# Start-up synchronisation of the Scalar engine in the `mix` phase

A Trainium2 kernel in raw Bass, reviewed for correctness before it was run.

## The reference

~~~python
import numpy as np
import jax
import jax.numpy as jnp
def _softmax(x, axis=-1):
    return jax.nn.softmax(x, axis=axis)
def _gelu(x):
    return jax.nn.gelu(x, approximate=True)
def _silu(x):
    return jax.nn.silu(x)
def _sigmoid(x):
    return jax.nn.sigmoid(x)
def _layernorm(x, axis=-1, eps=1e-05):
    m = jnp.mean(x, axis=axis, keepdims=True)
    v = jnp.var(x, axis=axis, keepdims=True)
    return (x - m) / jnp.sqrt(v + eps)
def _scatter_add(tgt, idx, src, axis=0):
    return tgt.at[idx].add(src)
def _segment_sum(src, seg, n):
    return jax.ops.segment_sum(src, seg, n)
kernel_name = 'mk_seq_preln_d2_jaxref_r8_9edeec'
def setup_inputs(seed: int=0):
    np.random.seed(seed)
    _w = jnp.asarray
    def _L0_attn_setup():
        import jax, jax.numpy as jnp
        import numpy as np
        B, T, D_MODEL = (2, 64, 128)
        D_INNER, D_HEAD, D_CONV = (256, 64, 4)
        N_HEADS, D_STATE = (32, 32)
        DT_MIN, DT_MAX, K_MAX, EPS = (0.0001, 0.1, 0.5, 1e-08)
        def _forward(x, W_in, dw_weight, dw_bias, W_bc, W_out, skip, A_log, dt_bias):
            Bsz, Tlen, D = x.shape
            DI, K = dw_weight.shape
            H, N = A_log.shape
            DH = DI // H
            proj = jnp.einsum('btd,od->bto', x, W_in)
            gate = proj[..., :DI]
            value_raw = proj[..., DI:2 * DI]
            params = proj[..., 2 * DI:].reshape(Bsz, Tlen, H, 2)
            xp = jnp.pad(value_raw, ((0, 0), (K - 1, 0), (0, 0)))
            conv = dw_bias + sum((xp[:, k:k + Tlen, :] * dw_weight[:, k] for k in range(K)))
            value = jax.nn.silu(conv)
            dt = jnp.clip(jax.nn.softplus(params[..., 0] + dt_bias), DT_MIN, DT_MAX)
            kd = K_MAX * jax.nn.sigmoid(params[..., 1])
            A = jnp.exp(A_log)
            bc = jnp.einsum('bti,oi->bto', value, W_bc).reshape(Bsz, Tlen, H, 4, N)
            bc = bc / (jnp.sqrt(jnp.sum(bc * bc, axis=-1, keepdims=True)) + EPS)
            Bz, Bx, Cz, Cx = (bc[..., 0, :], bc[..., 1, :], bc[..., 2, :], bc[..., 3, :])
            u = value.reshape(Bsz, Tlen, H, DH)
            def step(carry, inp):
                z, s = carry
                u_t, dt_t, k_t, Bz_t, Bx_t, Cz_t, Cx_t = inp
                dtE = dt_t[:, :, None, None]
                S = 1.0 / (1.0 + dt_t[..., None] * k_t[..., None] + (dt_t * dt_t)[..., None] * A)
                z = S[..., None] * (z - dtE * A[None, :, :, None] * s + dtE * (Bz_t[..., None] * u_t[:, :, None, :]))
                s = s + dtE * z + dtE * (Bx_t[..., None] * u_t[:, :, None, :])
                y = jnp.einsum('bhn,bhnd->bhd', Cz_t, z) + jnp.einsum('bhn,bhnd->bhd', Cx_t, s)
                return ((z, s), y)
            tm = lambda a: jnp.moveaxis(a, 1, 0)
            init = (jnp.zeros((Bsz, H, N, DH), x.dtype), jnp.zeros((Bsz, H, N, DH), x.dtype))
            _, ys = jax.lax.scan(step, init, (tm(u), tm(dt), tm(kd), tm(Bz), tm(Bx), tm(Cz), tm(Cx)))
            y = jnp.moveaxis(ys, 0, 1).reshape(Bsz, Tlen, DI)
            y = (y + skip * value) * jax.nn.silu(gate)
            return jnp.einsum('bti,oi->bto', y, W_out)
        key = jax.random.key(seed)
        ks = jax.random.split(key, 8)
        n = lambda k, sh, s=1.0: jax.random.normal(k, sh, jnp.float32) * s
        return {'x': n(ks[0], (B, T, D_MODEL)), 'W_in': n(ks[1], (2 * D_INNER + N_HEADS * 2, D_MODEL), D_MODEL ** (-0.5)), 'dw_weight': n(ks[2], (D_INNER, D_CONV), D_CONV ** (-0.5)), 'dw_bias': n(ks[3], (D_INNER,), 0.1), 'W_bc': n(ks[4], (N_HEADS * 4 * D_STATE, D_INNER), D_INNER ** (-0.5)), 'W_out': n(ks[5], (D_MODEL, D_INNER), D_INNER ** (-0.5)), 'skip': jnp.ones((D_INNER,), jnp.float32), 'A_log': n(ks[6], (N_HEADS, D_STATE), 0.5), 'dt_bias': n(ks[7], (N_HEADS,), 0.5)}
    _L0_attn_in = _L0_attn_setup()
    def _L0_ffn_setup():
        import jax, jax.numpy as jnp
        import numpy as np
        D_IN, D_HID = (128, 512)
        def _ternary(key, shape):
            return jax.random.randint(key, shape, -1, 2).astype(jnp.float32)
        def _tlin(x, w, s):
            return jnp.einsum('bsi,oi->bso', x, w) * s
        key = jax.random.key(seed)
        ks = jax.random.split(key, 12)
        inv = lambda fan: 1.0 / np.sqrt(fan).astype(np.float32)
        return {'x': jax.random.normal(ks[0], (4, 256, D_IN), dtype=jnp.float32), 'w1_w': _ternary(ks[1], (D_HID, D_IN)), 'w1_s': jax.random.uniform(ks[2], (D_HID,), dtype=jnp.float32) * inv(D_IN), 'w2_w': _ternary(ks[3], (D_HID, D_IN)), 'w2_s': jax.random.uniform(ks[4], (D_HID,), dtype=jnp.float32) * inv(D_IN), 'h1_w': _ternary(ks[5], (D_HID, D_HID)), 'h1_s': jax.random.uniform(ks[6], (D_HID,), dtype=jnp.float32) * inv(D_HID), 'h2_w': _ternary(ks[7], (D_HID, D_HID)), 'h2_s': jax.random.uniform(ks[8], (D_HID,), dtype=jnp.float32) * inv(D_HID), 'w3_w': _ternary(ks[9], (D_IN, D_HID)), 'w3_s': jax.random.uniform(ks[10], (D_IN,), dtype=jnp.float32) * inv(D_HID)}
    _L0_ffn_in = _L0_ffn_setup()
    def _L1_attn_setup():
        import jax, jax.numpy as jnp
        import numpy as np
        DIM = 128
        HEADS = 16
        DIM_HEAD = 64
        DIM_INNER = HEADS * DIM_HEAD
        SCALE = DIM_HEAD ** (-0.5)
        def rmsnorm(x, w):
            eps = jnp.asarray(jnp.finfo(x.dtype).eps, x.dtype)
            var = jnp.mean(jnp.square(x), axis=-1, keepdims=True)
            return x * jax.lax.rsqrt(var + eps) * w
        key = jax.random.key(seed)
        ks = jax.random.split(key, 6)
        tokens = jax.random.normal(ks[0], (2, 256, DIM), dtype=jnp.float32)
        norm_w = jnp.ones((DIM,), dtype=jnp.float32)
        Wq = jax.random.normal(ks[1], (DIM, DIM_INNER), dtype=jnp.float32) * 0.02
        Wkv = jax.random.normal(ks[2], (DIM, 2 * DIM_INNER), dtype=jnp.float32) * 0.02
        Wout = jax.random.normal(ks[3], (DIM_INNER, DIM), dtype=jnp.float32) * 0.02
        Wg = jax.random.normal(ks[4], (DIM, HEADS), dtype=jnp.float32) * 0.02
        return {'tokens': tokens, 'norm_w': norm_w, 'Wq': Wq, 'Wkv': Wkv, 'Wout': Wout, 'Wg': Wg}
    _L1_attn_in = _L1_attn_setup()
    def _L1_ffn_setup():
        import jax, jax.numpy as jnp
        import numpy as np
        D_IN, D_HID = (128, 512)
        def _ternary(key, shape):
            return jax.random.randint(key, shape, -1, 2).astype(jnp.float32)
        def _tlin(x, w, s):
            return jnp.einsum('bsi,oi->bso', x, w) * s
        key = jax.random.key(seed)
        ks = jax.random.split(key, 12)
        inv = lambda fan: 1.0 / np.sqrt(fan).astype(np.float32)
        return {'x': jax.random.normal(ks[0], (4, 256, D_IN), dtype=jnp.float32), 'w1_w': _ternary(ks[1], (D_HID, D_IN)), 'w1_s': jax.random.uniform(ks[2], (D_HID,), dtype=jnp.float32) * inv(D_IN), 'w2_w': _ternary(ks[3], (D_HID, D_IN)), 'w2_s': jax.random.uniform(ks[4], (D_HID,), dtype=jnp.float32) * inv(D_IN), 'h1_w': _ternary(ks[5], (D_HID, D_HID)), 'h1_s': jax.random.uniform(ks[6], (D_HID,), dtype=jnp.float32) * inv(D_HID), 'h2_w': _ternary(ks[7], (D_HID, D_HID)), 'h2_s': jax.random.uniform(ks[8], (D_HID,), dtype=jnp.float32) * inv(D_HID), 'w3_w': _ternary(ks[9], (D_IN, D_HID)), 'w3_s': jax.random.uniform(ks[10], (D_IN,), dtype=jnp.float32) * inv(D_HID)}
    _L1_ffn_in = _L1_ffn_setup()
    _d = {'L0_attn_x': _L0_attn_in['x'], 'L0_attn_W_in': _L0_attn_in['W_in'], 'L0_attn_dw_weight': _L0_attn_in['dw_weight'], 'L0_attn_dw_bias': _L0_attn_in['dw_bias'], 'L0_attn_W_bc': _L0_attn_in['W_bc'], 'L0_attn_W_out': _L0_attn_in['W_out'], 'L0_attn_skip': _L0_attn_in['skip'], 'L0_attn_A_log': _L0_attn_in['A_log'], 'L0_attn_dt_bias': _L0_attn_in['dt_bias'], 'L0_ffn_w1_w': _L0_ffn_in['w1_w'], 'L0_ffn_w1_s': _L0_ffn_in['w1_s'], 'L0_ffn_w2_w': _L0_ffn_in['w2_w'], 'L0_ffn_w2_s': _L0_ffn_in['w2_s'], 'L0_ffn_h1_w': _L0_ffn_in['h1_w'], 'L0_ffn_h1_s': _L0_ffn_in['h1_s'], 'L0_ffn_h2_w': _L0_ffn_in['h2_w'], 'L0_ffn_h2_s': _L0_ffn_in['h2_s'], 'L0_ffn_w3_w': _L0_ffn_in['w3_w'], 'L0_ffn_w3_s': _L0_ffn_in['w3_s'], 'L1_attn_norm_w': _L1_attn_in['norm_w'], 'L1_attn_Wq': _L1_attn_in['Wq'], 'L1_attn_Wkv': _L1_attn_in['Wkv'], 'L1_attn_Wout': _L1_attn_in['Wout'], 'L1_attn_Wg': _L1_attn_in['Wg'], 'L1_ffn_w1_w': _L1_ffn_in['w1_w'], 'L1_ffn_w1_s': _L1_ffn_in['w1_s'], 'L1_ffn_w2_w': _L1_ffn_in['w2_w'], 'L1_ffn_w2_s': _L1_ffn_in['w2_s'], 'L1_ffn_h1_w': _L1_ffn_in['h1_w'], 'L1_ffn_h1_s': _L1_ffn_in['h1_s'], 'L1_ffn_h2_w': _L1_ffn_in['h2_w'], 'L1_ffn_h2_s': _L1_ffn_in['h2_s'], 'L1_ffn_w3_w': _L1_ffn_in['w3_w'], 'L1_ffn_w3_s': _L1_ffn_in['w3_s']}
    _x0 = _d['L0_attn_x']
    _d['L0_attn_x'] = jax.random.normal(jax.random.fold_in(jax.random.key(seed), 1), (4, 512, 128), dtype=_x0.dtype)
    del _x0
    return _d
def reference(L0_attn_x, L0_attn_W_in, L0_attn_dw_weight, L0_attn_dw_bias, L0_attn_W_bc, L0_attn_W_out, L0_attn_skip, L0_attn_A_log, L0_attn_dt_bias, L0_ffn_w1_w, L0_ffn_w1_s, L0_ffn_w2_w, L0_ffn_w2_s, L0_ffn_h1_w, L0_ffn_h1_s, L0_ffn_h2_w, L0_ffn_h2_s, L0_ffn_w3_w, L0_ffn_w3_s, L1_attn_norm_w, L1_attn_Wq, L1_attn_Wkv, L1_attn_Wout, L1_attn_Wg, L1_ffn_w1_w, L1_ffn_w1_s, L1_ffn_w2_w, L1_ffn_w2_s, L1_ffn_h1_w, L1_ffn_h1_s, L1_ffn_h2_w, L1_ffn_h2_s, L1_ffn_w3_w, L1_ffn_w3_s):
    def _L0_attn_ref(x, W_in, dw_weight, dw_bias, W_bc, W_out, skip, A_log, dt_bias):
        import jax, jax.numpy as jnp
        import numpy as np
        B, T, D_MODEL = (2, 64, 128)
        D_INNER, D_HEAD, D_CONV = (256, 64, 4)
        N_HEADS, D_STATE = (32, 32)
        DT_MIN, DT_MAX, K_MAX, EPS = (0.0001, 0.1, 0.5, 1e-08)
        def _forward(x, W_in, dw_weight, dw_bias, W_bc, W_out, skip, A_log, dt_bias):
            Bsz, Tlen, D = x.shape
            DI, K = dw_weight.shape
            H, N = A_log.shape
            DH = DI // H
            proj = jnp.einsum('btd,od->bto', x, W_in)
            gate = proj[..., :DI]
            value_raw = proj[..., DI:2 * DI]
            params = proj[..., 2 * DI:].reshape(Bsz, Tlen, H, 2)
            xp = jnp.pad(value_raw, ((0, 0), (K - 1, 0), (0, 0)))
            conv = dw_bias + sum((xp[:, k:k + Tlen, :] * dw_weight[:, k] for k in range(K)))
            value = jax.nn.silu(conv)
            dt = jnp.clip(jax.nn.softplus(params[..., 0] + dt_bias), DT_MIN, DT_MAX)
            kd = K_MAX * jax.nn.sigmoid(params[..., 1])
            A = jnp.exp(A_log)
            bc = jnp.einsum('bti,oi->bto', value, W_bc).reshape(Bsz, Tlen, H, 4, N)
            bc = bc / (jnp.sqrt(jnp.sum(bc * bc, axis=-1, keepdims=True)) + EPS)
            Bz, Bx, Cz, Cx = (bc[..., 0, :], bc[..., 1, :], bc[..., 2, :], bc[..., 3, :])
            u = value.reshape(Bsz, Tlen, H, DH)
            def step(carry, inp):
                z, s = carry
                u_t, dt_t, k_t, Bz_t, Bx_t, Cz_t, Cx_t = inp
                dtE = dt_t[:, :, None, None]
                S = 1.0 / (1.0 + dt_t[..., None] * k_t[..., None] + (dt_t * dt_t)[..., None] * A)
                z = S[..., None] * (z - dtE * A[None, :, :, None] * s + dtE * (Bz_t[..., None] * u_t[:, :, None, :]))
                s = s + dtE * z + dtE * (Bx_t[..., None] * u_t[:, :, None, :])
                y = jnp.einsum('bhn,bhnd->bhd', Cz_t, z) + jnp.einsum('bhn,bhnd->bhd', Cx_t, s)
                return ((z, s), y)
            tm = lambda a: jnp.moveaxis(a, 1, 0)
            init = (jnp.zeros((Bsz, H, N, DH), x.dtype), jnp.zeros((Bsz, H, N, DH), x.dtype))
            _, ys = jax.lax.scan(step, init, (tm(u), tm(dt), tm(kd), tm(Bz), tm(Bx), tm(Cz), tm(Cx)))
            y = jnp.moveaxis(ys, 0, 1).reshape(Bsz, Tlen, DI)
            y = (y + skip * value) * jax.nn.silu(gate)
            return jnp.einsum('bti,oi->bto', y, W_out)
        return _forward(x, W_in, dw_weight, dw_bias, W_bc, W_out, skip, A_log, dt_bias)
    def _L0_ffn_ref(x, w1_w, w1_s, w2_w, w2_s, h1_w, h1_s, h2_w, h2_s, w3_w, w3_s):
        import jax, jax.numpy as jnp
        import numpy as np
        D_IN, D_HID = (128, 512)
        def _ternary(key, shape):
            return jax.random.randint(key, shape, -1, 2).astype(jnp.float32)
        def _tlin(x, w, s):
            return jnp.einsum('bsi,oi->bso', x, w) * s
        h = jax.nn.silu(_tlin(x, w1_w, w1_s)) * _tlin(x, w2_w, w2_s)
        h = jax.nn.gelu(_tlin(h, h1_w, h1_s), approximate=False)
        h = jax.nn.gelu(_tlin(h, h2_w, h2_s), approximate=False)
        return _tlin(h, w3_w, w3_s)
    def _L1_attn_ref(tokens, norm_w, Wq, Wkv, Wout, Wg):
        import jax, jax.numpy as jnp
        import numpy as np
        DIM = 128
        HEADS = 16
        DIM_HEAD = 64
        DIM_INNER = HEADS * DIM_HEAD
        SCALE = DIM_HEAD ** (-0.5)
        def rmsnorm(x, w):
            eps = jnp.asarray(jnp.finfo(x.dtype).eps, x.dtype)
            var = jnp.mean(jnp.square(x), axis=-1, keepdims=True)
            return x * jax.lax.rsqrt(var + eps) * w
        b, n, _ = tokens.shape
        x = rmsnorm(tokens, norm_w)
        q = x @ Wq
        kv = x @ Wkv
        k, v = jnp.split(kv, 2, axis=-1)
        def split_heads(t):
            return t.reshape(b, n, HEADS, DIM_HEAD).transpose(0, 2, 1, 3)
        q, k, v = map(split_heads, (q, k, v))
        sim = jnp.einsum('bhid,bhjd->bhij', q, k) * SCALE
        causal_mask = jnp.triu(jnp.ones((n, n), dtype=bool), k=1)
        sim = jnp.where(causal_mask, jnp.asarray(-jnp.finfo(sim.dtype).max, sim.dtype), sim)
        attn = jax.nn.softmax(sim, axis=-1)
        out = jnp.einsum('bhij,bhjd->bhid', attn, v)
        gates = jax.nn.sigmoid(x @ Wg)
        gates = gates.transpose(0, 2, 1)[..., None]
        out = gates * out
        out = out.transpose(0, 2, 1, 3).reshape(b, n, DIM_INNER)
        return out @ Wout
    def _L1_ffn_ref(x, w1_w, w1_s, w2_w, w2_s, h1_w, h1_s, h2_w, h2_s, w3_w, w3_s):
        import jax, jax.numpy as jnp
        import numpy as np
        D_IN, D_HID = (128, 512)
        def _ternary(key, shape):
            return jax.random.randint(key, shape, -1, 2).astype(jnp.float32)
        def _tlin(x, w, s):
            return jnp.einsum('bsi,oi->bso', x, w) * s
        h = jax.nn.silu(_tlin(x, w1_w, w1_s)) * _tlin(x, w2_w, w2_s)
        h = jax.nn.gelu(_tlin(h, h1_w, h1_s), approximate=False)
        h = jax.nn.gelu(_tlin(h, h2_w, h2_s), approximate=False)
        return _tlin(h, w3_w, w3_s)
    x = L0_attn_x
    x = x + _L0_attn_ref(_layernorm(x, axis=-1), L0_attn_W_in, L0_attn_dw_weight, L0_attn_dw_bias, L0_attn_W_bc, L0_attn_W_out, L0_attn_skip, L0_attn_A_log, L0_attn_dt_bias)
    x = x + _L0_ffn_ref(_layernorm(x, axis=-1), L0_ffn_w1_w, L0_ffn_w1_s, L0_ffn_w2_w, L0_ffn_w2_s, L0_ffn_h1_w, L0_ffn_h1_s, L0_ffn_h2_w, L0_ffn_h2_s, L0_ffn_w3_w, L0_ffn_w3_s)
    x = x + _L1_attn_ref(_layernorm(x, axis=-1), L1_attn_norm_w, L1_attn_Wq, L1_attn_Wkv, L1_attn_Wout, L1_attn_Wg)
    x = x + _L1_ffn_ref(_layernorm(x, axis=-1), L1_ffn_w1_w, L1_ffn_w1_s, L1_ffn_w2_w, L1_ffn_w2_s, L1_ffn_h1_w, L1_ffn_h1_s, L1_ffn_h2_w, L1_ffn_h2_s, L1_ffn_w3_w, L1_ffn_w3_s)
    return x
_drawn_inputs = setup_inputs
def setup_inputs(seed=0):
    import zlib
    import numpy as np
    out = dict(_drawn_inputs(seed))
    spreads = {'L0_attn_skip': (1.0, 0.2), 'L1_attn_norm_w': (1.0, 0.2)}
    factors = {}
    for name, (base, spread) in spreads.items():
        noise = np.random.default_rng([zlib.crc32(name.encode()), seed]).standard_normal(out[name].shape)
        drawn = base * np.exp(spread * noise) if base else spread * noise
        out[name] = jnp.asarray(drawn.astype(out[name].dtype))
    for name, factor in factors.items():
        out[name] = (out[name] * factor).astype(out[name].dtype)
    return out
~~~

## The kernel before

This version deadlocked:

~~~text
DeadlockException: Deadlock detected!
simulate(): machine quiescent with 45 timeline(s) still parked — deadlock:
  core 0 I-2531: parked on SemWait { wait: SyncWait { sync_type: semaphore, id: 140, ant_name: Some("mx_ent_ready"), wait_mode: sem_ge_imm, wait_value: Some(6), wait_reg: None }, receive_overhead_ns: 0 }
  core 0 I-2930: parked on DeviceAcquire { device: Engine { engine: PE, component: WAIT_STAGE }, role: OTHER, parts: DeviceParts { mask: 65535, mode: 0 } }
  core 0 I-2930: parked on SemWait { wait: SyncWait { sync_type: semaphore, id: 141, ant_name: Some("mx_ent"), wait_mode: sem_ge_imm, wait_value: Some(1), wait_reg: None }, receive_overhead_ns: 29 }
  core 0 I-2931: parked on DeviceAcquire { device: Engine { engine: PE, component: WAIT_STAGE }, role: OTHER, parts: DeviceParts { mask: 65535, mode: 0 } }
  core 0 I-2932: parked on DeviceAcquire { device: Engine { engine: PE, component: WAIT_STAGE }, role: OTHER, parts: DeviceParts { mask: 65535, mode: 0 } }
  core 0 I-2933: parked on DeviceAcquire { device: Engine { engine: PE, component: WAIT_STAGE }, role: OTHER, parts: DeviceParts { mask: 65535, mode: 0 } }
  core 0 I-2934: parked on DeviceAcquire { device: Engine { engine: PE, component: WAIT_STAGE }, role: OTHER, parts: DeviceParts { mask: 65535, mode: 0 } }
  core 0 I-2935: parked on DeviceAcquire { device: Engine { engine: PE, component: WAIT_STAGE }, role: OTHER, parts: DeviceParts { mask: 65535, mode: 0 } }
[cut]
~~~

Parts that the change does not touch are left out, as marked.

~~~python
from contextlib import ExitStack
import concourse.bass as bass
from concourse import mybir
F32 = mybir.dt.float32
ACT = mybir.ActivationFunctionType
ALU = mybir.AluOpType
AX = mybir.AxisListType
P = 128
B, T, D = 4, 512, 128
TOK = B * T
TILES = TOK // P
TPB = T // P
DI, H, N, KC = 256, 32, 32, 4
DH = DI // H
G4 = 4
HG = H // G4
HN = G4 * N
REC = 4 * HN
STEPS = 8
RINGX = 3
NBLK = P // STEPS
PREPARED = list(range(7, TILES * HG, HG))
RPRE = 2
HID = 512
HEADS, DHEAD = 16, 64
INNER = HEADS * DHEAD
DT_MIN, DT_MAX, K_MAX, NORM_EPS, LN_EPS = 1e-4, 0.1, 0.5, 1e-8, 1e-5
RMS_EPS = 1.1920928955078125e-07
MASKED = -1e30
class Kernel:
    def __init__(self, nc, ctx, debug):
        self.nc = nc
        self.debug = debug
        self.banks = ctx.enter_context(nc.psum_tensor("banks", [P, 8, 512], F32))
        self.bank = [self.banks[:, i] for i in range(8)]
        self.x = ctx.enter_context(nc.sbuf_tensor("x", [P, TILES, D], F32))
        self.ident = ctx.enter_context(nc.sbuf_tensor("ident", [P, P], F32))
        self.ffn_loaded = [nc.alloc_semaphore(f"ffn_loaded{n}") for n in range(2)]
        self.att_loaded = nc.alloc_semaphore("att_loaded")
def tools(nc, ctx):
# ... lines 41 to 46 left out
    def sb(name, *shape):
        return ctx.enter_context(nc.sbuf_tensor(name, list(shape), F32))
    def sem(name):
        sems.append(nc.alloc_semaphore(name))
# ... lines 51 to 55 left out
def front(k, m, ins, scratch):
    nc = k.nc
    with ExitStack() as ctx:
        sb, sem = tools(nc, ctx)
        PAD = KC - 1
        PCOL = 2 * H
        BIG = 1e18
# ... lines 63 to 91 left out
        AB = sb("AB", PCOL, H, N)
        A = sb("A", P, HN)
        C = sb("C", P, 2, STEPS, HN)
        X = sb("X", P, RINGX * STEPS, REC)
# ... lines 96 to 110 left out
        BC_LOADS = (10, 12, 13, 14)
# ... lines 112 to 114 left out
        DKB = k.bank[4:6]
        LFB, LPB = k.bank[6], k.bank[7]
        ABB = [k.bank[0], k.bank[1], k.bank[2]]
        PFB = [k.bank[4], k.bank[5]]
        BGB = [k.bank[6], k.bank[7]]
        GB, LGB = k.bank[4:6], k.bank[2:4]
        T2 = k.bank[0][:].rearrange("p (r c n) -> p r c n", r=2, c=2)
        BETA = k.bank[1][:].rearrange("p (h t) -> p h t", t=P)
        SLOTS = RINGX * STEPS
# ... lines 124 to 529 left out
def mix(k, m, ins, scratch, weights):
    nc = k.nc
    EARLY = TILES - TPB
    UNITS = TILES * HG
    PAIRS = UNITS // 2
    RL, RB, RC, RQ = 3, 3, 2, 4
    LEAD = 4
    DIAG = P + DH
    linked = [t for t in range(TILES) if t % TPB != TPB - 1]
    LINKS = len(linked)
    with ExitStack() as ctx:
# ... lines 541 to 572 left out
        s = {n: sem("mx_" + n) for n in (
            "own", "bcp", "eps", "mean", "var", "std", "rstd", "row",
            "o_loaded", "bc", "sq", "ss", "root", "rn", "scaled", "prod", "bt", "ca", "ct", "tp", "qk", "s",
            "pm", "masked", "uz", "hz_clear", "yg", "gs", "tk", "hT", "turned", "hz", "yg_done", "out", "oc", "x", "ygc",
            "ent_ready", "ent", "pick")}
        loaded = [sem(f"mx_tl{r}") for r in range(RL)]
# ... lines 579 to 585 left out
        TP, SE, SO, YG = k.bank[0], k.bank[1], k.bank[2], k.bank[3]
        SPARE = [TP, SE, SO]
        block = ctx.enter_context(nc.Block())
        def carried(t):
            return t % TPB != 0
        def passes_on(t):
            return t % TPB != TPB - 1
        def links(t, f):
            return 2 * linked.index(t) + f
        psi = scratch["psi"].rearrange("(g c) t f -> c t g f", g=HG)
        span = scratch["psi"].rearrange("(g c) t f -> c g (t f)", g=HG)[:, :, 2 * HN:2 * HN + P * REC].rearrange(
            "c g (t f) -> c t g f", f=REC)
        det = scratch["det"].rearrange("c t (g f) -> c t g f", g=HG)
        @block.sync
        def _(sp):
            for n in range(PAIRS):
                t, r = n // 4, n % RL
                g = slice(2 * (n % 4), 2 * (n % 4) + 2)
                if n == RL - 1:
                    sp.dma_start(w_out[:], ins["w_out"].rearrange("(c p) d -> p c d", p=P)).then_inc(s["o_loaded"], 16)
                    sp.dma_start(skip[:], ins["skip"].rearrange("(c p) -> p c", p=P), allow_slow_non_contiguous=True
                                 ).then_inc(s["o_loaded"], 16)
                    sp.wait_ge(s["ent_ready"], LINKS // 2)
                if n >= RL:
                    sp.wait_ge(s["prod"], 2 * (n - RL) + 2)
                    sp.wait_ge(s["ct"], 2 * (n - RL) + 2)
                sp.dma_start(rec[:, r, :, 0:4].rearrange("p g c n -> p g (c n)"), span[t, :, g]).then_inc(loaded[r], 16)
                sp.dma_start(rec[:, r, :, 4:8].rearrange("p g c n -> p g (c n)"), psi[t, 1:P + 1, g]).then_inc(loaded[r], 16)
                sp.dma_start(dd[:, r], det[t, :, g]).then_inc(dd_loaded[r], 16)
                if 2 * n + 5 in PREPARED:
                    e = PREPARED.index(2 * n + 5)
                    if e >= 2:
                        sp.wait_ge(s["bcp"], e - 1)
                    sp.dma_start(back[:, e % 2], scratch["bcs"][e]).then_inc(back_loaded[e % 2], 16)
            sp.wait_ge(s["bc"], projected(UNITS))
            load_ffn(sp, m, weights, k.ffn_loaded[0])
            sp.wait_ge(k.ffn_loaded[0], FFN_LOADS)
        @block.tensor
        def _(pe):
            def project(q):
                if q in PREPARED:
                    return
                if q >= 4:
                    pe.wait_ge(s["prod"], q - 3)
                project_unit(pe, m, q, k.bank[4 + q % 4][:]).then_inc(s["bc"], 1)
            def turn_both(q):
                pe.wait_ge(s["ct"], q + 1)
                pe.wait_ge(s["bt"], q + 1)
                if q >= 1:
                    pe.wait_ge(s["qk"], q)
                if q >= 10 and q % 4 == 2:
                    t, f, j = split(q - 7)
                    if passes_on(t):
                        pe.wait_ge(s["hz"], 2 * (links(t, f) + 1))
                    if f == 1:
                        pe.wait_ge(s["oc"], t + 1)
                for pair in range(2):
                    pe.transpose(TP[:, pair * P:(pair + 1) * P],
                                 ct[:, q % RC, 2 * pair:2 * pair + 2].rearrange("p i n -> p (i n)"), k.ident[:])
                for pair in range(2):
                    mm = pe.transpose(TP[:, (2 + pair) * P:(3 + pair) * P], bp[:, q // 2 % RB, 0, q % 2, 2 * pair:2 * pair + 2].rearrange("p l n -> p (l n)"),
                                      k.ident[:])
                mm.then_inc(s["tp"], 1)
            def scores(q):
                pe.wait_ge(s["qk"], q + 1)
                if q >= 2:
                    pe.wait_ge(s["pm"], q // 2 * 2)
                for pair in range(2):
                    for l in range(2):
                        lane = slice(64 * l, 64 * l + 64)
                        mm = pe.matmul((SE, SO)[l][:, (q % 2 * 2 + pair) * P:(q % 2 * 2 + pair + 1) * P], qk[lane, q % RQ, 1, pair],
                                       qk[lane, q % RQ, 0, pair])
                mm.then_inc(s["s"], 1)
            def outputs(q):
                t, f, j = split(q)
                pe.wait_ge(s["masked"], q // 2 + 1)
                if j == 0:
                    pe.wait_ge(s["uz"], 2 * t + 3)
                    if q > 0:
                        pe.wait_ge(s["ygc"], q // 4)
                    if carried(t):
                        pe.wait_ge(s["hz"], 2 * (links(t - 1, f) + 1))
                for i in range(4):
                    row = slice(32 * i, 32 * i + 32)
                    mm = pe.matmul(YG[row, 0:2 * N + P], uz[:, t % 2, f, P * j + 32 * i:P * j + 32 * i + 32], bp[:, q // 2 % RB, :, q % 2, i],
                                   start=(j == 0), stop=(j == 3 and not carried(t)))
                if carried(t):
                    for i in range(4):
                        row = slice(32 * i, 32 * i + 32)
                        mm = pe.matmul(YG[row, 2 * N:2 * N + P], hz[:, f, P * j + 32 * i:P * j + 32 * i + 32], qk[:, q % RQ, 0, i // 2],
                                       start=False, stop=(j == 3))
                if j == 1:
                    if q == 1:
                        pe.wait_ge(s["own"], 2)
                    for i in range(4):
                        row = slice(32 * i, 32 * i + 32)
                        mm = pe.matmul(YG[row, 2 * N:2 * N + P], own[:, f, row], m["valueT"][:, f, t * P:(t + 1) * P],
                                       start=False, stop=False)
                mm.then_inc(s["yg"], 1)
            def expand(n):
                for q in range(2):
                    for f in range(2):
                        for i in range(4):
                            mm = pe.matmul(SPARE[n % 3][32 * i:32 * i + 32, (2 * q + f) * P:(2 * q + f + 1) * P],
                                           pick[:, f, linked[2 * n + q]],
                                           m["phi"][:, i // 2, :, (i % 2) * 2 * N:(i % 2 + 1) * 2 * N])
                mm.then_inc(s["ent_ready"], 1)
            def turn_state(t, f):
                pe.wait_ge(s["hT"], links(t, f) + 1)
                pe.transpose(TP[:, 0:P], hT[:, f].rearrange("p a n -> p (a n)"), k.ident[:]).then_inc(s["turned"], 1)
            def project_out(t):
                pe.wait_ge(s["yg_done"], 2 * t + 2)
                if t == 0:
                    pe.wait_ge(s["o_loaded"], 32)
                for f in range(2):
                    mm = pe.matmul(TP[:, P:2 * P], yg[:, t % 2, f], w_out[:, f], start=(f == 0), stop=(f == 1))
                mm.then_inc(s["out"], 1)
            pe.sem_inc(s["bc"], 4)
            pe.wait_ge(s["pick"], 2)
            for n in range(LINKS // 2):
                if n >= 3:
                    pe.wait_ge(s["ent"], n - 2)
                expand(n)
            pe.wait_ge(s["ent"], LINKS // 2)
            for p in range(2 - LEAD, PAIRS + 2):
                if 0 <= p < PAIRS:
                    scores(2 * p)
                    scores(2 * p + 1)
                for u in range(2):
                    if 0 <= p + 1 < PAIRS:
                        turn_both(2 * p + 2 + u)
                    if 2 <= p + LEAD < PAIRS:
                        project(2 * (p + LEAD) + u)
                if p >= 3 and p % 2 == 1:
                    t, f, j = split(2 * (p - 2))
                    pe.wait_ge(s["qk"], min(2 * p + 4, UNITS))
                    if passes_on(t):
                        turn_state(t, f)
                    if f == 1:
                        project_out(t)
                if 0 <= p < PAIRS:
                    outputs(2 * p)
                    outputs(2 * p + 1)
        @block.scalar
        def _(act):
            def square(g):
                q = 2 * g + 1
                if q in PREPARED:
                    e = PREPARED.index(q)
                    act.wait_ge(back_loaded[e % 2], 16 * (e // 2 + 1))
                    act.wait_ge(s["prod"], q - 3)
                    act.copy(k.bank[4 + q % 4][:], back[:, e % 2]).then_inc(s["bcp"], 1)
                    act.wait_ge(s["bcp"], e + 1)
                act.wait_ge(s["bc"], projected(2 * g + 2))
                if g >= 1:
                    act.wait_ge(s["ss"], g)
                act.activation(sq[:], k.banks[:, 4 + 2 * (g % 2):6 + 2 * (g % 2)], ACT.Square).then_inc(s["sq"], 1)
            def root(g):
                act.wait_ge(s["ss"], g + 1)
                if g >= 2:
                    act.wait_ge(s["rn"], 2 * (g - 2) + 1)
                act.activation(nr[:, g % 2], ss[:, g % 2], ACT.Sqrt).then_inc(s["root"], 1)
            def copy_qk(q):
                act.wait_ge(s["tp"], q + 1)
                if q >= RQ:
                    act.wait_ge(s["yg"], q - RQ + 1)
                act.copy(qk[:, q % RQ].rearrange("p a b t -> p (a b t)"), TP[:]).then_inc(s["qk"], 1)
            def copy_scores(p):
                act.wait_ge(s["s"], 2 * p + 2)
                if p >= RB:
                    act.wait_ge(s["yg"], 2 * (p - RB) + 2)
                for l in range(2):
                    act.copy(bp[:, p % RB, 1:].rearrange("p b u (a l) t -> p l (u a) b t", l=2)[:, l],
                             (SE, SO)[l][:].rearrange("p (a b t) -> p a b t", a=4, b=2)).then_inc(s["pm"], 1)
            def take(n):
                act.wait_ge(s["yg"], 4 * n + 4)
                if n >= 2:
                    act.wait_ge(s["yg_done"], n - 1)
                    t, f = divmod(n - 2, 2)
                    if passes_on(t):
                        act.wait_ge(s["gs"], links(t, f) + 1)
                act.copy(ygc[:, n % 2], YG[:, 0:2 * N + P]).then_inc(s["ygc"], 1)
            def spread_state(t, f):
                act.wait_ge(s["turned"], links(t, f) + 1)
                act.wait_ge(s["hz_clear"], 1)
                act.wait_ge(s["yg"], HG * t + 4 * f + 4)
                for l in range(2):
                    lane = slice(64 * l, 64 * l + 64)
                    src = TP[lane, 0:P].rearrange("p (a l j d) -> p a l j d", a=2, l=2, j=4)[:, :, l]
                    dst = hz[lane, f].rearrange("p (j e) -> p j e", e=DIAG)[:, :, 0:P].rearrange(
                        "p j (a l e) -> p l a j e", a=2, l=2)[:, l, :, :, 0:DH]
                    act.copy(dst, src).then_inc(s["hz"], 1)
            def moments(t):
                act.wait_ge(s["x"], t + 1)
                act.activation(junk[:], k.x[:, t], ACT.Copy, scale=-1.0 / D, accum_out=nmean[:, t:t + 1]).then_inc(s["mean"], 1)
                act.wait_ge(s["mean"], t + 1)
                act.activation(junk[:], k.x[:, t], ACT.Square, bias=nmean[:, t:t + 1],
                               accum_out=var[:, t:t + 1]).then_inc(s["var"], 1)
            def deviation(b):
                own = slice(b * TPB, (b + 1) * TPB)
                act.wait_ge(s["eps"], 1)
                act.wait_ge(s["var"], TPB * (b + 1))
                act.activation(std[:, own], var[:, own], ACT.Sqrt, scale=1.0 / D, bias=eps[:, 0:1]).then_inc(s["std"], 1)
            act.wait_ge(s["hz_clear"], 1)
            act.sem_inc(s["sq"], 1)
            root(0)
            square(1)
            for n in range(LINKS // 2):
                act.wait_ge(s["ent_ready"], n + 1)
                act.copy(ent[:, 2 * n:2 * n + 2].rearrange("p t f c -> p (t f c)"), SPARE[n % 3][:]).then_inc(s["ent"], 1)
            root(1)
            act.wait_ge(s["o_loaded"], 32)
            for f in range(2):
                act.mul(own[:, f], k.ident[:], skip[:, f:f + 1]).then_inc(s["own"], 1)
            for p in range(2 - LEAD, PAIRS + 2):
                if 0 <= p < PAIRS:
                    copy_scores(p)
                if 2 <= p + LEAD - 1 < PAIRS:
                    root(p + LEAD - 1)
                if 0 <= p + 1 < PAIRS:
                    copy_qk(2 * p + 2)
                    copy_qk(2 * p + 3)
                if p >= 3 and p % 2 == 1:
                    t, f, j = split(2 * (p - 2))
                    if f == 1:
                        act.wait_ge(s["out"], t + 1)
                    if passes_on(t):
                        spread_state(t, f)
                    if f == 1:
                        if t > 0:
                            act.wait_ge(s["x"], t)
                        act.copy(oc[:], TP[:, P:2 * P]).then_inc(s["oc"], 1)
                if 2 <= p + LEAD < PAIRS:
                    square(p + LEAD)
                if 0 <= p < PAIRS and p % 2 == 1:
                    take(p // 2)
                b, i = divmod(p - 20, 16)
                if 0 <= b < B - 1:
                    if i < TPB:
                        moments(b * TPB + i)
                    elif i == TPB:
                        deviation(b)
        @block.vector
        def _(dve):
            def reduce(g):
                dve.wait_ge(s["sq"], g + 1)
                if g >= 2:
                    dve.wait_ge(s["root"], g - 1)
                dve.tensor_reduce(ss[:, g % 2].rearrange("p u a -> p (u a)"), sq[:].rearrange("p u (a n) -> p (u a) n", n=N),
                                  AX.X, ALU.add).then_inc(s["ss"], 1)
            def scale(g):
                t, f, j = split(2 * g)
                hg = 4 * f + j
                b = g % 2
                dve.wait_ge(s["root"], g + 1)
                dve.scalar_tensor_tensor(out=rn[:, 0], in0=nr[:, b], scalar=NORM_EPS, in1=m["W"][:, t, hg:hg + 2],
                                         op0=ALU.add, op1=ALU.mult).then_inc(s["rn"], 1)
                dve.wait_ge(s["rn"], 2 * g + 1)
                dve.reciprocal(rn[:, 1], rn[:, 0]).then_inc(s["rn"], 1)
                dve.wait_ge(s["bc"], projected(2 * g + 2))
                if fetched(2 * g + 2):
                    dve.wait_ge(s["bcp"], fetched(2 * g + 2))
                dve.wait_ge(s["rn"], 2 * g + 2)
                bank = k.banks[:, 4 + 2 * b:6 + 2 * b].rearrange("p u (a n) -> p (u a) n", n=N)
                dve.tensor_tensor(bank, bank, rn[:, 1].rearrange("p u a -> p (u a)").unsqueeze(2).broadcast_to([P, 32, N]),
                                  ALU.mult).then_inc(s["scaled"], 1)
            def products(q):
                n = q // 2
                if q % 2 == 0:
                    dve.wait_ge(loaded[n % RL], 32 * (n // RL) + 32)
                dve.wait_ge(s["scaled"], q // 2 + 1)
                if q >= 2:
                    dve.wait_ge(s["bt"], q - 1)
                    dve.wait_ge(s["ca"], q - 1)
                sc = k.bank[4 + q % 4][:].rearrange("p (a n) -> p a n", n=HN)
                dve.tensor_tensor(pp[:, q % 2].rearrange("p (a c) n -> p a c n", c=2),
                                  sc.unsqueeze(2).broadcast_to([P, 4, 2, HN]),
                                  rec[:, n % RL, q % 2].rearrange("p (a c) n -> p a c n", c=2), ALU.mult).then_inc(s["prod"], 1)
            def state(t, f):
                n = links(t, f)
                dve.wait_ge(s["ygc"], 2 * t + f + 1)
                if carried(t):
                    dve.wait_ge(s["hT"], links(t - 1, f) + 1)
                    dve.tensor_tensor(gs[:, f], ygc[:, f, 0:2 * N], hT[:, f, 0], ALU.add).then_inc(s["gs"], 1)
                else:
                    dve.tensor_copy(gs[:, f], ygc[:, f, 0:2 * N]).then_inc(s["gs"], 1)
                dve.wait_ge(s["gs"], n + 1)
                dve.wait_ge(s["ent"], LINKS // 2)
                dve.tensor_tensor(tk[:, f], ent[:, linked.index(t), f].rearrange("p (r c) -> p r c", r=2),
                                  gs[:, f].unsqueeze(1).broadcast_to([P, 2, 2 * N]), ALU.mult).then_inc(s["tk"], 1)
                dve.wait_ge(s["tk"], n + 1)
                if n >= 2:
                    dve.wait_ge(s["turned"], n - 1)
                tv = tk[:, f].rearrange("p r (c n) -> p r c n", c=2)
                dve.tensor_tensor(hT[:, f].rearrange("p a (r n) -> p a r n", r=2),
                                  tv[:, :, 0].unsqueeze(1).broadcast_to([P, 2, 2, N]),
                                  tv[:, :, 1].unsqueeze(1).broadcast_to([P, 2, 2, N]), ALU.add).then_inc(s["hT"], 1)
            def evacuate(t, f):
                tok = slice(t * P, (t + 1) * P)
                dve.wait_ge(s["ygc"], 2 * t + f + 1)
                if t >= 2:
                    dve.wait_ge(s["out"], t - 1)
                dve.tensor_tensor(yg[:, t % 2, f], ygc[:, f, 2 * N:], m["gateT"][:, f, tok], ALU.mult).then_inc(s["yg_done"], 1)
            def invert(b):
                own = slice(b * TPB, (b + 1) * TPB)
                dve.wait_ge(s["std"], b + 1)
                dve.reciprocal(rstd[:, own], std[:, own]).then_inc(s["rstd"], 1)
            dve.memset(eps[:], LN_EPS).then_inc(s["eps"], 1)
            reduce(0)
            scale(0)
            dve.memset(hz[:], 0.0).then_inc(s["hz_clear"], 1)
            for q in range(UNITS):
                products(q)
                g = q // 2 + 1
                if g < PAIRS:
                    if q % 2 == 0:
                        reduce(g)
                    else:
                        scale(g)
                if q >= 10 and q % 4 == 2:
                    t, f, j = split(q - 7)
                    if passes_on(t):
                        state(t, f)
                    evacuate(t, f)
                if q % 2 == 0 and q // 2 % 16 == 12 and q // 2 >= 28:
                    invert(q // 32 - 1)
            evacuate(TILES - 1, 0)
            evacuate(TILES - 1, 1)
        @block.gpsimd
        def _(pool):
            def expand_u(t):
                for f in range(2):
                    if t >= 2:
                        pool.wait_ge(s["yg"], HG * (t - 1))
                    dst = uz[:, t % 2, f].rearrange("p (j e) -> p j e", e=DIAG)[:, :, 0:P].rearrange(
                        "p j (i e) -> p j i e", i=4)[:, :, :, 0:DH]
                    pool.tensor_copy(dst, m["u"][:, t, f * P:(f + 1) * P].rearrange("p (i j d) -> p j i d", i=4, j=4)
                                     ).then_inc(s["uz"], 1)
            def residual(t):
                pool.wait_ge(s["oc"], t + 1)
                pool.tensor_tensor(k.x[:, t], k.x[:, t], oc[:], ALU.add).then_inc(s["x"], 1)
            def normalise(t):
                pool.wait_ge(s["rstd"], t // TPB + 1)
                pool.wait_ge(s["yg_done"], 2 * t + 2)
                pool.tensor_scalar(rows[:, t], k.x[:, t], nmean[:, t:t + 1], rstd[:, t:t + 1], ALU.add,
                                   ALU.mult).then_inc(s["row"], 1)
            def mask(p):
                pool.wait_ge(s["pm"], 2 * p + 2)
                v = bp[:, p % RB, 1:].rearrange("p b u i t -> p b (u i) t")
                pool.affine_select(out=v, in_=v, compare_op=ALU.is_ge, fill=0.0, base=0,
                                   pattern=[[2 * N, 2], [0, 2 * G4], [1, 2 * N]], channel_multiplier=-1
                                   ).then_inc(s["masked"], 1)
            def combine(q):
                pr = pp[:, q % 2]
                pool.wait_ge(s["prod"], q + 1)
                if q // 2 >= RB:
                    pool.wait_ge(s["yg"], 2 * (q // 2 - RB) + 2)
                if q >= RC:
                    pool.wait_ge(s["tp"], q - RC + 1)
                cv = ct[:, q % RC].rearrange("p i (c n) -> p c i n", c=2)
                pool.tensor_tensor(cv, pr[:, 4:6].rearrange("p c (i n) -> p c i n", n=N),
                                   pr[:, 6:8].rearrange("p c (i n) -> p c i n", n=N), ALU.add).then_inc(s["ca"], 1)
                bv = bp[:, q // 2 % RB, 0, q % 2].rearrange("p i (c n) -> p c i n", c=2)
                pool.tensor_tensor(bv, pr[:, 1:3].rearrange("p c (i n) -> p c i n", n=N),
                                   pr[:, 3::-3].rearrange("p c (i n) -> p c i n", n=N), ALU.subtract).then_inc(s["bt"], 1)
                pool.wait_ge(s["ca"], q + 1)
                if q % 2 == 0:
                    pool.wait_ge(dd_loaded[q // 2 % RL], 16 * (q // 2 // RL) + 16)
                pool.tensor_tensor(cv, cv, dd[:, q // 2 % RL, q % 2].rearrange("p (i n) -> p i n", n=N).unsqueeze(1)
                                   .broadcast_to([P, 2, G4, N]), ALU.mult).then_inc(s["ct"], 1)
            for f in range(2):
                lanes = k.ident[:].rearrange("p (f j t) -> p f t j", f=2, j=4)[:, f]
                pool.tensor_copy(pick[:, f].rearrange("p t (j d) -> p t j d", j=4),
                                 lanes.unsqueeze(3).broadcast_to([P, TILES, 4, DH])).then_inc(s["pick"], 1)
            pool.memset(uz[:], 0.0).then_inc(s["uz"], 1)
            pool.wait_ge(s["uz"], 1)
            expand_u(0)
            expand_u(1)
            combine(0)
            for p in range(-1, PAIRS):
                if p + 1 < PAIRS:
                    combine(2 * p + 3)
                if p >= 0:
                    mask(p)
                if p + 2 < PAIRS:
                    combine(2 * p + 4)
                if p >= 7 and p % 4 == 3:
                    residual(p // 4 - 1)
                if p >= 4 and p % 4 == 1 and p // 4 + 1 < TILES:
                    expand_u(p // 4 + 1)
                if p >= 28 and p % 16 >= 12:
                    normalise(TPB * (p // 16 - 1) + p % 16 - 12)
            residual(TILES - 1)
FFN_LOADS = 16 * 7
def ffn_weights(m):
    flat = m["w_bc"][:].rearrange("p c o -> p (c o)")
    KH = HID // P
    return {
        "w12": flat[:, 0:1024].rearrange("p (a o) -> p a o", a=2),
        "h12": flat[:, 1024:5120].rearrange("p (a c o) -> p a c o", a=2, c=KH),
        "w3": flat[:, 5120:5632].rearrange("p (c d) -> p c d", c=KH),
        "s12": flat[:, 5632:5648].rearrange("p (a c) -> p a c", a=4),
        "s3": flat[:, 5648:5776],
    }
# ... lines 990 to 998 left out
def ffn(k, m, layer, attention_ins=None, out=None):
    nc = k.nc
    KH = HID // P
    SLOTS = 3
    LAST = B - 1
    NEXT = 2 * TPB if attention_ins is not None else 0
# ... lines 1005 to 1008 left out
    AFTER = {"up": ("gated", 1), "h1": ("gelu1", 2), "h2": ("gelu2", 2), "out": ("added", 2)}
# ... lines 1010 to 1198 left out
ATT_LOADS = 16 * 3
# ... lines 1200 to 1207 left out
def attention(k, m, ins, weights):
    ORDER = (3, 0, 2, 1)
    nc = k.nc
    PAIRS = HEADS // 2
    GROUPS = B * PAIRS
    UNITS = GROUPS * TPB
    COUPLES = UNITS // 2
    LAG = 2
    RP = 2 * (LAG + 1)
    RQK = 3
    RA = PAIRS + TPB
    LAST_SQRT = COUPLES - 2
    HALF = TILES // 2
    EARLY = TILES - TPB
    with ExitStack() as ctx:
# ... lines 1223 to 1255 left out
        S = [k.banks[:, 0:2], k.banks[:, 2:4]]
        TR, OB, PJ = (k.bank[4], k.bank[5]), k.bank[6], k.bank[7]
# ... lines 1258 to 1593 left out
def build(nc, a, out, debug):
    with ExitStack() as ctx:
        k = Kernel(nc, ctx, debug)
        psi = nc.dram_tensor("psi", [P, P + 1, REC], F32, kind="ExternalOutput" if debug else "Internal").ap()
        det = nc.dram_tensor("det", [TILES, P, H * N], F32, kind="ExternalOutput" if debug else "Internal").ap()
        bcs = nc.dram_tensor("bcs", [len(PREPARED), P, 4 * HN], F32, kind="ExternalOutput" if debug else "Internal").ap()
# ... lines 1600 to 1617 left out
def dump(k, m, out):
    nc = k.nc
    with ExitStack() as ctx:
# ... lines 1621 to 1624 left out
        def _(sp):
            n = 0
            for name, t in m.items():
                if name == "valueT": continue
                o = k.nc.dram_tensor("dbg_" + name, list(t.shape), F32, kind="ExternalOutput").ap()
                sp.dma_start(o, t[:]).then_inc(d, 16)
                n += 16
            o = nc.dram_tensor("x1", [P, TILES, D], F32, kind="ExternalOutput").ap()
            sp.dma_start(o, k.x[:]).then_inc(d, 16)
            sp.wait_ge(d, n + 16)
FFN_INS = ("w1", "w2", "h1", "h2", "w3", "s12", "s3")
DEBUG = False
def kernel(**inputs):
# ... lines 1638 to 1668 left out
    aps = {n: nc.dram_tensor("in_" + n, v.shape, F32, kind="ExternalInput").ap() for n, v in arrays.items()}
    out = nc.dram_tensor("out_0", [TOK, D], F32, kind="ExternalOutput").ap()
# ... lines 1671 to 1674 left out
~~~

## The change

The `mix` phase takes over units that the earlier phase has already projected and squared, so it starts by crediting `bc` and `sq` and then runs the first reduce, root and scale while the state-expansion factors are copied out. The edit drops the Scalar engine's opening wait on the clearing of `hz`, so that it can credit `sq` at once. The Vector engine can then run `reduce(0)` and `scale(0)` first and clear `hz` afterwards. The clearing is still awaited in `spread_state`, where `hz` is first filled.

~~~diff
--- before.py
+++ after.py
@@ -785,9 +785,8 @@
                 own = slice(b * TPB, (b + 1) * TPB)
                 act.wait_ge(s["eps"], 1)
                 act.wait_ge(s["var"], TPB * (b + 1))
                 act.activation(std[:, own], var[:, own], ACT.Sqrt, scale=1.0 / D, bias=eps[:, 0:1]).then_inc(s["std"], 1)
-            act.wait_ge(s["hz_clear"], 1)
             act.sem_inc(s["sq"], 1)
             root(0)
             square(1)
             for n in range(LINKS // 2):
~~~

## The check

The check is the build for the chip, then a run in the instruction-level simulator with its race detector on. The run must end, and the outputs must be finite and agree with the reference within bounds. The ways it can end:

A. it passes
B. a data race: two accesses to the same memory (SBUF, PSUM or DRAM) that nothing orders, a PSUM bank conflict among them
C. a semaphore race: a wait that different increments can meet, or an increment or clear that is not ordered with a wait and can change what the wait sees
D. deadlock or hang: instructions wait on each other for ever, whether the build finds the cycle, the simulator stops, or the run times out
E. NaN or inf turns up in an output or on the way
F. wrong values: finite, but they differ from the reference by more than the check allows
G. a read of memory that was never written or still holds another tile's data, or an access out of bounds
H. the build refuses the kernel: no space, an operand or instruction that the hardware rules do not allow, or a check of the builder such as low-precision accumulation
I. the chip stops the program with an error

## The review, before the run

**The cycle that stopped the earlier version.** The Scalar engine waited for `hz_clear` before `act.sem_inc(s["sq"], 1)`. The Vector engine clears `hz` only after `reduce(0)`, which waits for `sq >= 1`. PE then stopped at `ent >= 1`, with three expansions done. SP stopped at `ent_ready >= 6`. Both match the printed waits. Removing the wait cuts this cycle.

**Start-up, retraced.**
- The Scalar engine credits `sq` to 1. `reduce(0)` gives `ss` 1, `root(0)` gives `root` 1, and `scale(0)` needs `bc >= 2`.
- `pe.sem_inc(s["bc"], 4)` is PE's first instruction, so that wait is met.
- `square(1)` needs `bc >= 4` and `ss >= 1`. It reads banks 6 and 7 while `scale(0)` rewrites banks 4 and 5, so no bank is shared.
- `square(1)` overwrites `sq` only after `reduce(0)` has read it.
- The six `ent` copies follow. PE waits `ent >= n - 2` before reusing one of three banks and `ent >= 6` before the main loop. SP's wait for 6 is met.
- `root(1)` needs `ss >= 2`. `reduce(1)` sits after `products(0)` and needs only `loaded[0] >= 32`, `scaled >= 1` and `sq >= 2`. None of these depends on `root(1)`.
- `o_loaded >= 32` is safe, because SP issues both loads before its `ent_ready` wait.

**What the removed wait protected.** `hz` is written by the memset and by `spread_state`, and read by `outputs`. `spread_state` keeps `act.wait_ge(s["hz_clear"], 1)`. PE reads only when `carried(t)`, after `hz >= 2 * (links(t - 1, f) + 1)`, so memset, copy and matmul are ordered transitively. `eps` has its own wait in `deviation`. Nothing else visible leaned on the removed line.

**Semaphore counts.** `bc` ends at 4 + 108 = 112. That equals 128 units less 16 prepared ones, if `projected` counts as its name says. The credits are ordered before later increments: `project(4)` needs `prod >= 1`, which follows `scale(0)`, and `square(1)` needs `reduce(0)`. `hz_clear` reaches 1 and is only waited for at 1.

**Main loop, first trips.**
- `combine(4)` needs `tp >= 3`, from `turn_both(2)`, which needs `qk >= 2` and `ct >= 3`. Both come earlier.
- `square(3)` needs `back_loaded[0] >= 16`, issued at SP trip 1, and `prod >= 4`.
- At p = 3, `turn_state(0, 0)` needs `hT >= 1` from Vector unit 10. That needs `ygc >= 1` from `take(0)` at p = 1.
- At p = 5, `project_out(0)` needs `yg_done >= 2` from Vector unit 14. That needs `take(1)` at p = 3.

**Tail.** `take(31)` needs `yg_done >= 30`, supplied at unit 126. The last two `evacuate` calls feed `project_out(15)` at p = 65, and `residual(15)` follows `oc` 16.

**PSUM reuse.** The Trainium skill's PSUM page says two engines on the same bank and quadrant collide even at different columns. `turn_state` and `project_out` share bank 0 with `copy_qk` and `spread_state`.
- PE waits for `qk` up to `min(2 * p + 4, UNITS)` before writing.
- The Scalar engine waits for `out` before `spread_state` when f is 1.
- `turn_both` waits for `hz` and `oc` before overwriting bank 0.
- Banks 4 to 7 are reused after `prod >= q - 3`.
- Banks 1 and 2 are reused after `pm`.

**Same-engine hazards.** `rn` is guarded by its own counts and by `scaled`. `nr` and `ss` alternate under `rn` and `root`. `gs`, `tk` and `hT` are each awaited.

**Least trust.** Crediting `sq` asserts that `front` left squares of units 0 and 1 in the very tile `mix` calls `sq`, with units 0 to 3 in banks 4 to 7. That code and the allocation are not shown. If the tile were fresh, `reduce(0)` would read unwritten bytes. Nothing past the stall has been shown to run in this arrangement. Any aliasing of `phi` with `rec`, `back` or `w_out` is also out of sight, though SP's wait for `ent_ready` before slot 2 suggests it was considered.

Shapes and numerics are not altered by the edit.

Chances: A 75%, B 8%, C 2%, D 5%, E 1%, F 4%, G 3%, H 1%, I 1%.

Forecast: A

## The result

The version passed the check. It also gave the right result on a Trainium2 chip.

## Why

**What stood in the way before.** In the earlier version the Scalar engine's first instruction was `act.wait_ge(s["hz_clear"], 1)`. The credit `act.sem_inc(s["sq"], 1)` came after it. On the Vector engine, `reduce(0)` came right after the `eps` memset and opened with `dve.wait_ge(s["sq"], g + 1)`, which is `sq >= 1`. `scale(0)` followed, and only then `dve.memset(hz[:], 0.0).then_inc(s["hz_clear"], 1)`.

The Scalar engine therefore waited for a memset that lay behind a Vector wait, and that wait needed a credit that lay behind the Scalar wait. The printed stalls follow from this. PE reached `pe.wait_ge(s["ent"], n - 2)` at n = 3, wanting `ent >= 1`. SP wanted `ent_ready >= 6` and could have seen at most 3. The printed part of the report does not include the Scalar or Vector waits themselves. The code gives that cycle, and the pass after removing one line confirms it.

**Why the removed wait protected nothing.** It could not return before `reduce(0)`, and `reduce(0)` could not start before the credit. In that arrangement it could only block. The real ordering for `hz` is still in `spread_state`, at `act.wait_ge(s["hz_clear"], 1)` before the copies. PE reads `hz` only in `outputs`, where at j = 0 it first waits `pe.wait_ge(s["hz"], 2 * (links(t - 1, f) + 1))`. Memset, copy and matmul are chained.

**Start-up now runs through.**
- The credit makes `sq` 1, so `reduce(0)` raises `ss` to 1 and `root(0)` raises `root` to 1.
- `scale(0)` also needs `bc` for two units, and `square(1)` needs it for four. `pe.sem_inc(s["bc"], 4)` is PE's first instruction and covers both.
- The six `ent` copies then release PE.
- `root(1)` needs `ss >= 2`. That comes from `reduce(1)` after `products(0)`, which needs slot 0 of `rec`. SP loads that slot in trip 0, before its `ent_ready` wait in trip 2.

**Small slips that would have closed the loop again (not run).**
- With the `sq` credit after `root(0)`, the Scalar engine would wait for `ss >= 1` while `reduce(0)` waited for the credit.
- With the `bc` credit after the expansions, PE would stop at `ent >= 1`. The copies that raise `ent` sit after `square(1)`, which would be waiting for `bc >= 4`.

**Buffers at the start.** `square(1)` overwrites `sq` only after `act.wait_ge(s["ss"], g)`, so `reduce(0)` has read it. It reads banks 6 and 7 while `scale(0)` rewrites banks 4 and 5.

**PSUM in the loop.** The Trainium skill's page "PSUM — Partial Sum Buffer" says that two engines on one bank and quadrant collide even at disjoint columns, and that different row tiles must not write one bank at once. Bank 0 is handed to the Scalar engine by `tp`, `turned` and `out`, and back to PE by `qk`, `hz` and `oc`. In `scores`, the two 64-partition lanes write to different banks through `(SE, SO)[l]`.

**Counts.** `bc` gets 4, then 124 units less 16 prepared ones, which makes 112.

**What is not settled.** The pass shows that the handover of `sq` and banks 4 to 7 from `front` is right in value. It does not show which lines of `front` order it. It also does not show how much slack each wait has.

## On a chip

The race detector looks for PSUM bank conflicts, but a simulator pass alone may leave open other things that the PSUM page of the Trainium skill describes for silicon, such as `has_written` bits that persist from an earlier kernel. Here the version also gave the right result on a Trainium2 chip. Whether it does so on every run and at other timings is not shown.

## The review in hindsight

The forecast was right. The deciding step was the opening one: it read the Scalar wait, `reduce(0)` and the `hz` memset as a two-engine cycle, matched the stalled PE and SP waits to it, and then said "Removing the wait cuts this cycle." It did not stop there. It retraced the start-up against `pe.sem_inc(s["bc"], 4)`, the six `ent` copies and SP's first trips, so a second cycle behind the first was looked for and none was found. It also found the retained `hz_clear` wait in `spread_state`, which answers the race question for `hz`.

One shorter argument was available. The removed wait could return only after `reduce(0)`, which itself needed the Scalar credit, so in that arrangement it could not have ordered anything that ran. It does not replace the review's check that "Nothing else visible leaned on the removed line", because code that now runs past the old stall may still need that order.

The doubt about `sq` as inherited from `front` was a fair reserve, and the pass closes it as far as values go.

## What to carry to other kernels

When a wait is removed to break a deadlock, first find the instruction that raises its semaphore and everything that instruction waits for. If the chain leads back behind the wait itself, the wait could only block. Then find the waits that still order every reader and writer of the buffer, here `hz_clear` and `yg` in `spread_state` and `hz` in `outputs`. Finally, retrace the start-up past the old stall, because start-up credits such as those for `sq` and `bc` must stand, on the engine that gives them, before the first wait that depends on them; check also what makes the credited data ready by then.
